# A change to a kernel

A Trainium2 kernel in raw Bass. Each change is traced through the code before it is run; then its result is given, and at the end why.

## The inputs

From the reference program:

~~~python
kernel_name = 'mk_decoder_postln_d2_seqx_r4_2741c6'
~~~

The reference program's inputs, by name, type and shape:

~~~text
x: float32 [2, 1024, 256]
ctx_1024: float32 [2, 77, 256]
L0_attn_q_w1: float32 [256, 1024]
L0_attn_q_b1: float32 [1024]
L0_attn_q_w2: float32 [1024, 256]
L0_attn_q_b2: float32 [256]
L0_attn_k_w1: float32 [256, 1024]
L0_attn_k_b1: float32 [1024]
L0_attn_k_w2: float32 [1024, 256]
L0_attn_k_b2: float32 [256]
L0_attn_v_w1: float32 [256, 1024]
L0_attn_v_b1: float32 [1024]
L0_attn_v_w2: float32 [1024, 256]
L0_attn_v_b2: float32 [256]
L0_attn_proj_w: float32 [256, 256]
L0_attn_proj_b: float32 [256]
L0_xattn_Wq: float32 [1024, 256]
L0_xattn_Wk: float32 [256, 256]
L0_xattn_Wv: float32 [256, 256]
L0_xattn_Wo: float32 [256, 1024]
L0_ffn_gate_w: float32 [8, 256]
L0_ffn_w_gate: float32 [8, 256, 352]
L0_ffn_w_up: float32 [8, 256, 352]
L0_ffn_w_down: float32 [8, 352, 256]
L0_ffn_sw_gate: float32 [256, 704]
L0_ffn_sw_up: float32 [256, 704]
L0_ffn_sw_down: float32 [704, 256]
L1_attn_ln_w: float32 [256]
L1_attn_ln_b: float32 [256]
L1_attn_w_slow: float32 [256, 3088]
L1_attn_w_out: float32 [1024, 256]
L1_xattn_w_concat: float32 [256, 256]
L1_ffn_w1_w: float32 [1024, 256]
L1_ffn_w1_s: float32 [1024]
L1_ffn_w2_w: float32 [1024, 256]
L1_ffn_w2_s: float32 [1024]
L1_ffn_h1_w: float32 [1024, 1024]
L1_ffn_h1_s: float32 [1024]
L1_ffn_h2_w: float32 [1024, 1024]
L1_ffn_h2_s: float32 [1024]
L1_ffn_w3_w: float32 [256, 1024]
L1_ffn_w3_s: float32 [256]
~~~

## The kernel

This version passes the check below. Parts that the changes do not touch are left out, as marked.

~~~python
from contextlib import ExitStack
import concourse.bass as bass
from concourse import mybir
F32 = mybir.dt.float32
F32R = mybir.dt.float32r
ALU = mybir.AluOpType
ACT = mybir.ActivationFunctionType
AX = mybir.AxisListType
P = 128
B, N, D = 2, 1024, 256
T = B * N
NT = T // P
# ... lines 13 to 15 left out
GW = T // G
NH = 16
HD = D // NH
HID = 1024
KH = HID // P
S = 77
FL = NH * S
FB = -(-FL // P)
E, F = 8, 352
NE = E + 2
EPS = 1e-5
ds = bass.ds
class Ctx:
    def __init__(self, nc, stack):
        self.nc, self.stack = nc, stack
    def sb(self, name, shape, dt=F32):
        return self.stack.enter_context(self.nc.sbuf_tensor(name, shape, dt))
    def ps(self, name, shape, dt=F32):
        return self.stack.enter_context(self.nc.psum_tensor(name, shape, dt))
    def sems(self, *names):
        return [self.stack.enter_context(self.nc.semaphore(n)) for n in names]
def ring(per_loop, i, j, depth):
    return per_loop * i + max(0, j - depth + 1)
def self_attention_qkv(nc, glob, w, scr):
    with ExitStack() as stack:
# ... lines 41 to 48 left out
        full = c.sb("qkv_full", [P, GW])
# ... lines 50 to 52 left out
        loaded, h_ready, h_done, o_ready, o_done, parts_ready, st0, st1 = c.sems(
            "a_loaded", "a_h_ready", "a_h_done", "a_o_ready", "a_o_done", "a_parts_ready", "a_st0", "a_st1")
        stored = [st0, st1]
        V = glob["V"]
        NLOAD = 16 * 12
        with nc.Block() as block:
            @block.sync
            def _(sp):
# ... lines 61 to 66 left out
                sp.dma_start(b2v[:], w["b2v"].to_broadcast([P, D])).then_inc(loaded, 16)
                sp.dma_start(glob["X"][:], w["x"].rearrange("(t p) d -> p t d", p=P)).then_inc(glob["x_loaded"], 16)
                with sp.Fori(0, B) as b:
                    for half in range(2):
                        for j in range(4):
                            br, mt = j // 2, j % 2
                            sp.wait_ge(parts_ready, 8 * b + 4 * half + j + 1)
                            sp.dma_start(
                                scr["qk"][br, :, ds(b * D + mt * P, P), half * 512:half * 512 + 512]
# ... lines 76 to 80 left out
            def _(pe):
                pe.wait_ge(loaded, NLOAD)
                with pe.Fori(0, G) as t:
                    def up(br):
                        for m in range(KH):
                            j = br * KH + m
                            pe.wait_ge(h_done, ring(3 * KH, t, j, 4))
                            for k in range(KD):
                                mm = pe.matmul(hb[:, j % 4], w1[:, br, k, m * P:m * P + P],
                                               xT[:, k, ds(t * GW, GW)], start=k == 0, stop=k == KD - 1)
                            mm.then_inc(h_ready, 1)
                    def down(br):
                        pe.wait_ge(h_done, 3 * KH * t + (br + 1) * KH)
                        for u in range(2 if br < 2 else GT):
                            j = 2 * br + u
                            pe.wait_ge(o_done, ring(8, t, j, 2))
                            for k in range(KH):
                                if br < 2:
                                    mm = pe.matmul(ob[:, j % 2], w2[:, br, k, u * P:u * P + P],
                                                   hid[:, br, k], start=k == 0, stop=k == KH - 1)
                                else:
                                    mm = pe.matmul(ob[:, j % 2, 0:D], hid[:, br, k, u * P:u * P + P],
                                                   w2[:, br, k], start=k == 0, stop=k == KH - 1)
                            mm.then_inc(o_ready, 1)
# ... lines 105 to 110 left out
            @block.scalar
            def _(act):
                act.wait_ge(loaded, NLOAD)
                with act.Fori(0, G) as t:
                    for j in range(3 * KH):
                        br, m = j // KH, j % KH
                        act.wait_ge(h_ready, 3 * KH * t + j + 1)
                        act.activation(hid[:, br, m], hb[:, j % 4], ACT.Gelu,
                                       bias=b1[:, br, m:m + 1]).then_inc(h_done, 1)
            @block.vector
            def _(dve):
                dve.memset(V[:, :, :, HD:HD + 1], 1.0)
                dve.wait_ge(loaded, NLOAD)
                with dve.Fori(0, G) as t:
                    for j in range(8):
                        if j < 4:
                            br, mt = j // 2, j % 2
                            dve.drain()
                            dve.wait_ge(o_ready, 8 * t + j + 1)
                            dve.tensor_scalar(full[:], ob[:, j % 2], b2[:, br, mt:mt + 1], None,
                                              ALU.add).then_inc(o_done, 1)
                            dve.drain()
                            dve.wait_ge(stored[j % 2], 16 * (2 * t + j // 2))
                            dve.tensor_copy(parts[:, j % 2, 0], full[:])
                            dve.drain()
                            dve.tensor_tensor(parts[:, j % 2, 1], full[:], parts[:, j % 2, 0].bitcast(F32),
                                              ALU.subtract).then_inc(parts_ready, 1)
                        else:
                            dve.wait_ge(o_ready, 8 * t + j + 1)
                            v = V[:, ds(t * GT + j - 4, 1), :, 0:HD].rearrange("p a h d -> p (a h) d")
                            dve.tensor_tensor(v, ob[:, j % 2, 0:D].rearrange("p (h d) -> p h d", h=NH),
                                              b2v[:].rearrange("p (h d) -> p h d", h=NH),
                                              ALU.add).then_inc(o_done, 1)
            @block.gpsimd
            def _(pool):
                pool.memset(glob["ident"][:], 0.0)
                pool.drain()
                pool.affine_select(out=glob["ident"][:], in_=glob["ident"][:], compare_op=ALU.not_equal,
                                   fill=1.0, base=0, pattern=[[-1, P]], channel_multiplier=1)
                pool.memset(glob["mhalf"][:], -0.5)
# ... lines 151 to 165 stand in the diff
        nmp = c.sb("at_nmp", [NQ, 2, P], F32R)
        outT = c.sb("at_outT", [P, 512])
        rc = c.sb("at_rc", [P, 4])
        s1 = c.ps("at_s1", [P, 2, 512])
        s2 = c.ps("at_s2", [P, 2, 512])
# ... lines 171 to 192 stand in the diff
                sp.wait_ge(const_ready, 1)
                def load(n, p):
                    for part in range(2):
                        for k in (part, part + 2):
                            sp.dma_start(qs[k * HD:(k + 1) * HD, p].bitcast(F32),
                                         scr["qk"][0, part, ds(n * HD, HD), :]).then_inc(ld[p], 16)
                        for k in (2 * part, 2 * part + 1):
                            sp.dma_start(ks[k * HD:(k + 1) * HD, p].bitcast(F32),
                                         scr["qk"][1, part, ds(n * HD, HD), :]).then_inc(ld[p], 16)
                    sp.dma_start(qs[4 * HD:KR, p].bitcast(F32), zero[:].bitcast(F32)).then_inc(ld[p], 16)
                def maxima(n, p):
                    sp.wait_ge(nmp_ready, n + 1)
# ... lines 205 to 234 stand in the diff
                def turn_out(n, qh):
                    pe.wait_ge(out_ready, 2 * n + qh + 1)
                    pe.wait_ge(to_done, 2 * n + qh)
                    for st in range(4):
                        t = pe.transpose(to[:, st * P:st * P + P], outT[:, st * P:st * P + P], ident[:])
                    t.then_inc(to_ready, 1)
                def values(n, p, s):
                    qh, kt = s // NQ, s % NQ
                    pe.wait_ge(p_ready, 16 * n + s + 1)
                    if s == 0:
# ... lines 245 to 293 stand in the diff
                    dve.wait_ge(s1_ready, 16 * n + u + 1)
                    dve.reduce_max(mx[:, u // 2, u % 2:u % 2 + 1], s1[:, u % 2], AX.X).then_inc(s1_done, 1)
# ... lines 296 to 305 stand in the diff
                    dve.drain()
                    dve.tensor_tensor(nmp[:, 1], nmT[:], nmp[:, 0].bitcast(F32), ALU.subtract)\
# ... lines 308 to 357 stand in the diff
        pe.wait_ge(s["tb_done"], ring(per, g, k, 2))
        for st in range(GT):
            t = pe.transpose(tb[:, k, st * P:st * P + P], xs[:, st, k * P:k * P + P], ident[:])
        t.then_inc(s["tb_ready"], 1)
def stage_group(pool, s, g, xs, src, per=2):
    pool.wait_ge(s["tb_ready"], per * g)
    pool.tensor_copy(xs[:], src[:, ds(g * GT, GT), :]).then_inc(s["xs_ready"], 1)
def rstd_group(pool, s, n, mv, rstd, glob, k):
    eps, mhalf = glob["eps"], glob["mhalf"]
    pool.wait_ge(s["mv_ready"], n)
    pool.tensor_tensor(rstd[:], mv[:, :, 1], eps[:].to_broadcast([P, k]), ALU.add)
    pool.drain()
    pool.tensor_tensor(rstd[:], rstd[:], mhalf[:].to_broadcast([P, k]), ALU.pow).then_inc(s["rstd_ready"], 1)
def stats(dve, s, r, st6, mv, k):
    dve.drain()
    for i in range(k):
        dve.bn_stats(st6[:, i], r(i))
    dve.drain()
    for i in range(k):
        a = dve.bn_aggr(mv[:, i], st6[:, i])
    a.then_inc(s["mv_ready"], 1)
def attention_out(nc, glob, w):
    with ExitStack() as stack:
        c = Ctx(nc, stack)
        xs = c.sb("c_xs", [P, GT, D])
        xT = c.sb("c_xT", [P, KD, GW])
        pw = c.sb("c_pw", [P, KD, D])
        pb = c.sb("c_pb", [P, D])
        r = c.sb("c_r", [P, GT, D])
        st6 = c.sb("c_st6", [P, GT, 6])
        mv = c.sb("c_mv", [P, GT, 2])
        rstd = c.sb("c_rstd", [P, GT])
        tb = c.ps("c_tb", [P, 2, 512])
        acc = c.ps("c_acc", [P, 4, 512])
        names = ["loaded", "xs_ready", "tb_ready", "tb_done", "acc_ready", "acc_done", "mv_ready", "rstd_ready"]
        s = dict(zip(names, c.sems(*["c_" + n for n in names])))
        X, ident = glob["X"], glob["ident"]
        with nc.Block() as block:
            @block.sync
            def _(sp):
                sp.dma_start(pw[:], w["proj_w"].rearrange("(k p) n -> p k n", p=P)).then_inc(s["loaded"], 16)
                sp.dma_start(pb[:], w["proj_b"].to_broadcast([P, D])).then_inc(s["loaded"], 16)
            @block.gpsimd
            def _(pool):
                with pool.Fori(0, G) as g:
# ... lines 403 to 405 left out
            def _(pe):
                pe.wait_ge(s["loaded"], 32)
                with pe.Fori(0, G) as g:
                    turn_group(pe, s, g, xs, tb, ident)
                    pe.wait_ge(s["tb_done"], 2 * g + 2)
                    for st in range(GT):
                        pe.wait_ge(s["acc_done"], GT * g)
                        for k in range(KD):
                            mm = pe.matmul(acc[:, st, 0:D], xT[:, k, st * P:st * P + P], pw[:, k],
                                           start=k == 0, stop=k == KD - 1)
                        mm.then_inc(s["acc_ready"], 1)
            @block.scalar
            def _(act):
                with act.Fori(0, G) as g:
# ... lines 420 to 423 left out
            def _(dve):
                dve.wait_ge(s["loaded"], 32)
                with dve.Fori(0, G) as g:
                    dve.drain()
                    for st in range(GT):
                        dve.wait_ge(s["acc_ready"], GT * g + st + 1)
                        dve.tensor_tensor(r[:, st], acc[:, st, 0:D], pb[:], ALU.add).then_inc(s["acc_done"], 1)
                    dve.drain()
                    dve.tensor_tensor(r[:], r[:], X[:, ds(g * GT, GT), :], ALU.add)
                    stats(dve, s, lambda i: r[:, i], st6, mv, GT)
                    dve.wait_ge(s["rstd_ready"], g + 1)
                    for st in range(GT):
                        dve.tensor_scalar(X[:, ds(g * GT + st, 1), :].rearrange("p a d -> p (a d)"), r[:, st],
                                          mv[:, st, 0:1], rstd[:, st:st + 1], ALU.subtract, ALU.mult)
def cross_attention(nc, glob, w, scr, first):
    tag = "e" if first else "h"
    scale = 64.0 ** -0.5 if first else float(HD) ** -0.5
    with ExitStack() as stack:
# ... lines 442 to 445 left out
        BS = B * S
        LAST = FL - (FB - 1) * P
        with ExitStack() as inner:
            d = Ctx(nc, inner)
            cT = d.sb(tag + "_cT", [P, KD, BS])
            loaded, kv_ready, kv_done, m_ready, m_done, o_ready, o_done, stored, back, zeroed = d.sems(
                *[tag + "p_" + n for n in ("loaded", "kv_ready", "kv_done", "m_ready", "m_done", "o_ready",
                                           "o_done", "stored", "back", "zeroed")])
            if first:
# ... lines 455 to 459 left out
                vstage = d.sb("e_vstage", [S, B, NH, D])
# ... lines 461 to 465 left out
                with nc.Block() as block:
# ... lines 467 to 482 left out
                    def _(pe):
                        pe.wait_ge(loaded, 80)
                        for kv, wt in enumerate((wk, wv)):
                            for mt in range(KD):
                                for k in range(KD):
                                    mm = pe.matmul(kvb[:, kv, mt * BS:(mt + 1) * BS], wt[:, k, mt * P:mt * P + P],
                                                   cT[:, k], start=k == 0, stop=k == KD - 1)
                            mm.then_inc(kv_ready, 1)
                        pe.wait_ge(kv_done, 2)
                        for rt in range(KH):
                            for half in range(2):
# ... lines 494 to 498 left out
                                for k in range(KD):
                                    mm = pe.matmul(mb[:, half, k * BS:(k + 1) * BS], wq[rows, rt, k * P:k * P + P],
                                                   kvT[rows, 0, tile], start=True, stop=True)
                                mm.then_inc(m_ready, 1)
                                if j >= 4:
                                    pe.wait_ge(o_done, j - 3)
                                for b in range(B):
                                    mm = pe.matmul(vb[0:S, 2 * (rt % 2) + half, b * D:(b + 1) * D],
                                                   kvT[rows, 1, tile, b * S:(b + 1) * S], wo[rows, rt],
                                                   start=True, stop=True)
                                mm.then_inc(o_ready, 1)
# ... lines 510 to 530 left out
            else:
                wc = d.sb("h_wc", [P, KD, D])
                vb = d.ps("h_vb", [P, 2, 512])
                with nc.Block() as block:
                    @block.sync
                    def _(sp):
                        sp.dma_start(wc[:], w["WcT"].rearrange("(k p) n -> p k n", p=P)).then_inc(loaded, 16)
                        sp.wait_ge(zeroed, 1)
                        for h in range(NH):
                            r0 = (h % 8) * HD
                            sp.dma_start(keys[r0:r0 + HD, :, h // 8, h * S:(h + 1) * S],
                                         w["ctxT"][h * HD:(h + 1) * HD].rearrange("r (b s) -> r b s", b=B))\
# ... lines 543 to 552 left out
                    def _(pe):
                        pe.wait_ge(loaded, 16 * (NH + 1))
                        for j in range(B * FB):
# ... lines 556 to 559 left out
                            for k in range(KD):
                                mm = pe.matmul(vb[0:rows, j % 2, 0:D], keys[:, b, k, blk * P:blk * P + rows],
                                               wc[:, k], start=k == 0, stop=k == KD - 1)
                            mm.then_inc(o_ready, 1)
# ... lines 564 to 568 left out
        mx = c.sb(tag + "_mx", [P, 2, NH])
        sm = c.sb(tag + "_sm", [P, 2, NH])
# ... lines 571 to 576 left out
        names = ["xs_ready", "tb_ready", "tb_done", "s_ready", "d_ready", "e_ready", "p_ready",
                 "acc_ready", "acc_done", "mv_ready", "rstd_ready"]
        s = dict(zip(names, c.sems(*[tag + "_" + n for n in names])))
# ... lines 580 to 586 left out
        with nc.Block() as block:
            @block.gpsimd
            def _(pool):
                with pool.Fori(0, G) as g:
# ... lines 591 to 593 left out
            def _(pe):
                with pe.Fori(0, G) as g:
                    b = g // 2
                    def scores(st):
                        pe.wait_ge(s["d_ready"], GT * g + st)
                        for group in products:
                            for i, (a, z, k) in enumerate(group):
                                mm = pe.matmul(sc[:, a:z], xT[:, k, st * P:st * P + P],
                                               keys[:, ds(b, 1), k, a:z].rearrange("p a n -> p (a n)"),
                                               start=i == 0, stop=i == len(group) - 1)
                        mm.then_inc(s["s_ready"], 1)
# ... lines 605 to 607 left out
                    for st in range(GT):
                        if st < GT - 1:
                            scores(st + 1)
                        pe.wait_ge(s["p_ready"], GT * g + st + 1)
                        for q in range(NB3):
                            j = KD + NB3 * st + q
                            pe.wait_ge(s["tb_done"], ring(PER, g, j, 2))
# ... lines 615 to 620 left out
                        pe.wait_ge(s["acc_done"], ring(GT, g, st, 2))
                        for blk in range(FB):
                            rows = P if blk < FB - 1 else LAST
                            mm = pe.matmul(acc[:, st % 2, 0:D], pT[0:rows, blk],
                                           vals[0:rows, ds(b, 1), blk].rearrange("p a n -> p (a n)"),
                                           start=blk == 0, stop=blk == FB - 1)
                        mm.then_inc(s["acc_ready"], 1)
            @block.scalar
            def _(act):
                with act.Fori(0, G) as g:
# ... lines 631 to 633 left out
                    def exps(st):
                        act.wait_ge(s["d_ready"], GT * g + st + 1)
                        act.activation(pr[:, st % 2], pr[:, st % 2], ACT.Exp, scale=scale)\
                           .then_inc(s["e_ready"], 1)
                    exps(0)
                    for st in range(GT):
                        if st < GT - 1:
                            exps(st + 1)
                        for q in range(NB3):
# ... lines 643 to 647 left out
                            else:
                                full = (FB - 1) % 4
                                act.copy(pT[:, 4 * q:FB - 1], tb[:, j % 2, 0:full * P]
                                         .rearrange("p (a n) -> p a n", n=P))
                                act.copy(pT[0:LAST, FB - 1], tb[0:LAST, j % 2, full * P:full * P + P])\
                                   .then_inc(s["tb_done"], 1)
            @block.vector
            def _(dve):
                with dve.Fori(0, G) as g:
                    def shift(st):
# ... lines 658 to 662 left out
                        dve.tensor_tensor(pr[:, q].rearrange("p (h s) -> p h s", s=S),
                                          sc[:, 0:FL].rearrange("p (h s) -> p h s", s=S),
                                          mx[:, q].rearrange("p (h a) -> p h a", a=1).to_broadcast([P, NH, S]),
                                          ALU.subtract).then_inc(s["d_ready"], 1)
                    def norm(st):
# ... lines 668 to 670 left out
                        dve.tensor_reduce(sm[:, q], e, AX.X, ALU.add)
                        dve.drain()
                        dve.reciprocal(sm[:, q], sm[:, q])
                        dve.drain()
                        dve.tensor_tensor(e, e, sm[:, q].rearrange("p (h a) -> p h a", a=1)
                                          .to_broadcast([P, NH, S]), ALU.mult).then_inc(s["p_ready"], 1)
                    def residual(st):
                        dve.wait_ge(s["acc_ready"], GT * g + st + 1)
                        dve.tensor_tensor(r[:, st], acc[:, st % 2, 0:D],
                                          X[:, ds(g * GT + st, 1), :].rearrange("p a d -> p (a d)"),
                                          ALU.add).then_inc(s["acc_done"], 1)
# ... lines 682 to 691 left out
                    for st in range(GT):
                        dve.tensor_scalar(X[:, ds(g * GT + st, 1), :].rearrange("p a d -> p (a d)"), r[:, st],
                                          mv[:, st, 0:1], rstd[:, st:st + 1], ALU.subtract, ALU.mult)
def mixture_of_experts(nc, glob, w):
    FT = -(-F // P)
    FP = [min(P, F - P * i) for i in range(FT)]
    with ExitStack() as stack:
        c = Ctx(nc, stack)
        xs = c.sb("f_xs", [P, GT, D])
        XT = c.sb("f_XT", [P, KD, T])
# ... lines 702 to 728 left out
        s = dict(zip(names, c.sems(*["f_" + n for n in names])))
# ... lines 730 to 732 left out
        with nc.Block() as block:
            @block.sync
            def _(sp):
                def load(e, p):
                    sp.dma_start(wgu[:, p], w["w_gu"][ds(e, 1)].rearrange("a u (k p) f -> p (a u) k f", p=P))\
                      .then_inc(wl[p], 16)
                    sp.dma_start(wd[:, p, 0:FT - 1], w["w_dn"][ds(e, 1), 0:(FT - 1) * P]
                                 .rearrange("a (k p) d -> p (a k) d", p=P)).then_inc(wl[p], 16)
                    sp.dma_start(wd[0:FP[-1], p, FT - 1], w["w_dn"][ds(e, 1), (FT - 1) * P:F]
                                 .rearrange("a p d -> p (a d)")).then_inc(wl[p], 16)
# ... lines 743 to 750 left out
            def _(pool):
# ... lines 752 to 758 left out
                with pool.Fori(0, NE // 2) as i:
                    for p in range(2):
                        e = 2 * i + p
                        pool.wait_ge(s["acc_done"], NT * e)
                        pool.tensor_copy(ce[:, p:p + 1], comb[:, ds(e, 1)]).then_inc(s["ce_ready"], 1)
# ... lines 764 to 766 left out
            def _(pe):
                pe.wait_ge(s["loaded"], 16)
                with pe.Fori(0, G) as g:
# ... lines 770 to 772 left out
                    for k in range(KD):
                        mm = pe.matmul(acc[0:E, 0], gw[:, k], XT[:, k, ds(g * GW, GW)], start=k == 0,
                                       stop=k == KD - 1)
                    mm.then_inc(s["l_ready"], 1)
# ... lines 777 to 780 left out
                with pe.Fori(0, NE // 2) as i:
                    for p in range(2):
                        e = 2 * i + p
                        def up(g):
                            for hm in range(FT):
                                j = FT * g + hm
                                pe.wait_ge(s["h_done"], ring(HPE, e, j, 2))
                                if j == 0:
                                    pe.wait_ge(wl[p], 48 * (i + 1))
                                for u in range(2):
                                    for k in range(KD):
                                        mm = pe.matmul(gu[0:FP[hm], j % 2, u],
# ... lines 793 to 795 left out
                                mm.then_inc(s["gu_ready"], 1)
                        def down(g):
                            pe.wait_ge(s["h_done"], HPE * e + FT * (g + 1))
                            for st in range(GT):
                                pe.wait_ge(s["acc_done"], ring(NT, e, GT * g + st, 2))
                                for hm in range(FT):
                                    mm = pe.matmul(acc[:, st % 2, 0:D], hid[0:FP[hm], g % 2, hm, st * P:st * P + P],
                                                   wd[0:FP[hm], p, hm], start=hm == 0, stop=hm == FT - 1)
                                mm.then_inc(s["acc_ready"], 1)
# ... lines 805 to 810 left out
            def _(act):
                with act.Fori(0, G) as g:
                    for k in range(KD):
                        act.wait_ge(s["tb_ready"], KD * g + k + 1)
                        act.copy(XT[:, k, ds(g * GW, GW)], tb[:, k]).then_inc(s["tb_done"], 1)
                    act.wait_ge(s["sub_ready"], 2 * g + 2)
                    act.activation(pe_[:], lg[:], ACT.Exp).then_inc(s["exp_ready"], 1)
                with act.Fori(0, NE) as e:
                    for j in range(HPE):
                        act.wait_ge(s["gu_ready"], HPE * e + j + 1)
                        act.wait_ge(s["h_done"], ring(HPE, e, j, 2))
# ... lines 822 to 824 left out
            def _(dve):
# ... lines 826 to 839 left out
                with dve.Fori(0, G) as g:
# ... lines 841 to 849 left out
                    dve.tensor_tensor(lg[:], tmp[:], wide(m0), ALU.subtract).then_inc(s["sub_ready"], 1)
# ... lines 851 to 880 left out
                    dve.tensor_tensor(comb[:, 0:E, ds(g * GT, GT)].rearrange("p e s -> p s e"), hot1[:], hot2[:],
                                      ALU.add).then_inc(s["x_ready"], 1)
                with dve.Fori(0, NE // 2) as i:
                    for p in range(2):
                        e = 2 * i + p
                        def hidden(g):
                            for hm in range(FT):
# ... lines 888 to 890 left out
                                dve.tensor_tensor(hid[0:n, g % 2, hm], sg[0:n, j % 2], gu[0:n, j % 2, 1],
                                                  ALU.mult).then_inc(s["h_done"], 1)
                        def add_up(g):
                            if g == 0:
                                dve.wait_ge(s["ce_ready"], e + 1)
                            for st in range(GT):
                                t = g * GT + st
                                dve.wait_ge(s["acc_ready"], NT * e + t + 1)
                                dve.scalar_tensor_tensor(out=X[:, t], in0=acc[:, st % 2, 0:D],
                                                         scalar=ce[:, p, t:t + 1], in1=X[:, t], op0=ALU.mult,
                                                         op1=ALU.add).then_inc(s["acc_done"], 1)
# ... lines 902 to 912 left out
def delta_rule(nc, glob, w):
# ... lines 914 to 916 left out
    with ExitStack() as stack:
# ... lines 918 to 946 left out
        s = dict(zip(names, c.sems(*["g_" + n for n in names])))
# ... lines 948 to 950 left out
        with nc.Block() as block:
            @block.sync
            def _(sp):
# ... lines 954 to 956 left out
                sp.dma_start(lnw[:], w["ln_w"].to_broadcast([P, D])).then_inc(s["loaded"], 16)
                sp.dma_start(lnb[:], w["ln_b"].to_broadcast([P, D])).then_inc(s["loaded"], 16)
            @block.gpsimd
            def _(pool):
                def dot_products(p):
                    pool.wait_ge(s["qk_ready"], p + 1)
                    q0, k0, q1, k1 = qk[:, 0, 0], qk[:, 0, 1], qk[:, 1, 0], qk[:, 1, 1]
                    for i, (a, b) in enumerate(((k0, q0), (k0, k1), (k0, q1), (k1, q1))):
                        pool.tensor_tensor(prod[:, i], a, b, ALU.mult).then_inc(s["prod_ready"], 1)
# ... lines 966 to 979 left out
            def _(pe):
                def project(p):
# ... lines 982 to 989 left out
                    for j in range(2 * CH):
# ... lines 991 to 999 left out
                        for k in range(KD):
                            mm = pe.matmul(ch[:, j % 3, 0:width], hT[:, tm, k], ws[:, k, q * 512:q * 512 + width],
                                           start=k == 0, stop=k == KD - 1)
                        mm.then_inc(s["ch_ready"], 1)
                def project_out(p):
# ... lines 1005 to 1012 left out
                    for tm in range(2):
                        pe.wait_ge(s["tb_done"], 4 * p + 2 * tm + 2)
                        pe.wait_ge(s["acc_done"], 2 * p)
                        for k in range(KH):
                            mm = pe.matmul(acc[:, tm, 0:D], oT[:, tm, k], wo[:, k], start=k == 0, stop=k == KH - 1)
# ... lines 1018 to 1133 left out
def gated_mlp(nc, glob, w, y):
    with ExitStack() as stack:
# ... lines 1136 to 1157 left out
        with nc.Block() as block:
# ... lines 1159 to 1178 left out
            def _(pe):
                pe.wait_ge(s["loaded"], NL)
                with pe.Fori(0, G) as g:
                    turn_group(pe, s, g, xs, tb, ident)
                    pe.wait_ge(s["tb_done"], 2 * g + 2)
                    for m in range(KH):
                        pe.wait_ge(s["ab_done"], ring(KH, g, m, 2))
                        for i in range(2):
                            for k in range(KD):
                                mm = pe.matmul(hb[:, 2 * (m % 2) + i], wab[:, i, k, m * P:m * P + P], xT[:, k],
                                               start=k == 0, stop=k == KD - 1)
                        mm.then_inc(s["ab_ready"], 1)
                    for layer in range(2):
# ... lines 1192 to 1195 left out
                        for m in range(KH):
                            pe.wait_ge(s["h_done"], ring(2 * KH, g, KH * layer + m, 4))
                            for k in range(KH):
                                mm = pe.matmul(hb[:, m % 4], wh[:, layer, k, m * P:m * P + P], h[:, layer, k],
# ... lines 1200 to 1202 left out
                    for st in range(GT):
                        pe.wait_ge(s["acc_done"], ring(GT, g, st, 2))
                        for k in range(KH):
                            mm = pe.matmul(acc[:, st % 2, 0:D], h[:, 0, k, st * P:st * P + P], w3[:, k],
# ... lines 1207 to 1209 left out
            def _(act):
                act.wait_ge(s["loaded"], NL)
                with act.Fori(0, G) as g:
# ... lines 1213 to 1220 left out
                    for layer in range(2):
                        for m in range(KH):
                            act.wait_ge(s["h_ready"], 2 * KH * g + KH * layer + m + 1)
                            act.activation(h[:, 1 - layer, m], hb[:, m % 4], ACT.Gelu,
                                           scale=sc[:, 2 + layer, m:m + 1]).then_inc(s["h_done"], 1)
# ... lines 1226 to 1256 left out
            glob["V"] = ca.sb("V", [P, NT, NH, HD + 1])
# ... lines 1258 to 1321 left out
~~~

## The check

Each version is built for the chip and then run in the instruction-level simulator with its race detector on. The run must end, and the outputs must be finite and agree with the reference within bounds. A version can fail by a data race, a semaphore race, a deadlock, NaN or inf, wrong values, a read of memory that it has not written, or a refusal by the build. The simulator fills memory that was never written with NaN and refuses most reads of bytes that still belong to an earlier tile. The race detector takes semaphore waits and drains, with what follows from them, as order. Queue order serves between TensorE's matmuls and transposes, except in the row-tile case below; on another engine it does not order a compute instruction's write after an earlier compute instruction's read, whatever the distance. It also counts as data races, when nothing orders them, two engines on one PSUM bank and 32-partition quadrant, reads included; two matmuls from different row tiles of one tiling mode into one bank and quadrant; and two Pool instructions in which different Q7 cores both read or both write the same 16 partitions, the cores being counted from each operand's start partition. A wait on an engine's compute instruction covers its earlier compute instructions. Most reads of SBUF or PSUM bytes last written under another tensor's name are refused, padding included.

## Change 1, to the kernel above

~~~diff
--- before.py
+++ after.py
@@ -151,15 +151,24 @@
                 pool.memset(glob["eps"][:], EPS)
 def self_attention_heads(nc, glob, scr):
     NQ = N // P
+    VR = 66
+    SB = 4
+    LAG = 3
     KR = 4 * HD + 2
     NLD = 16 * 9
     with ExitStack() as stack:
         c = Ctx(nc, stack)
-        qs = c.sb("at_qs", [KR, 2, N], F32R)
-        ks = c.sb("at_ks", [KR, 2, N], F32R)
+        qs = c.sb("at_qs", [KR, SB, N], F32R)
+        ks = c.sb("at_ks", [KR, SB, N], F32R)
         zero = c.sb("at_zero", [2, N], F32R)
-        vs = c.sb("at_vs", [P, 2, NQ, HD + 1])
-        probs = c.sb("at_probs", [P, 2, NQ, 512])
+        vs = c.sb("at_vs", [P, 2, NQ - 1, VR], F32R)
+        vs7 = c.sb("at_vs7", [P, 2, VR])
+        pfull = c.sb("at_pfull", [P, NQ - 1, 512])
+        pfull7 = c.sb("at_pfull7", [P, 2, 512])
+        phi = c.sb("at_phi", [P, 2, NQ - 1, 512], F32R)
+        plo = c.sb("at_plo", [P, 2, NQ - 1, 512], F32R)
+        olo = c.sb("at_olo", [P, 4, HD + 1])
+        osum = c.sb("at_osum", [P, 4, HD + 1])
         mx = c.sb("at_mx", [P, NQ, 2])
         nm = c.sb("at_nm", [P, NQ])
         nmT = c.sb("at_nmT", [NQ, P])
@@ -171,22 +180,26 @@
         pv = c.ps("at_pv", [P, 2, 512])
         tm = c.ps("at_tm", [P, 512])
         to = c.ps("at_to", [P, 512])
-        (ld0, ld1, mrow0, mrow1, s1_ready, s1_done, s2_ready, p_ready, v_ready, pv_ready, out_ready, to_ready,
-         to_done, nm_ready, tm_ready, nmp_ready, const_ready) = c.sems(
-            "b_ld0", "b_ld1", "b_mrow0", "b_mrow1", "b_s1_ready", "b_s1_done", "b_s2_ready", "b_p_ready",
+        ld = c.sems(*[f"b_ld{i}" for i in range(SB)])
+        mrow = c.sems(*[f"b_mrow{i}" for i in range(SB)])
+        (s1_ready, s1_done, s2_ready, p_ready, v_ready, pv_ready, out_ready, to_ready,
+         to_done, nm_ready, tm_ready, nmp_ready, const_ready, lo_pool, lo_dve) = c.sems(
+            "b_s1_ready", "b_s1_done", "b_s2_ready", "b_p_ready",
             "b_v_ready", "b_pv_ready", "b_out_ready", "b_to_ready", "b_to_done", "b_nm_ready", "b_tm_ready",
-            "b_nmp_ready", "b_const_ready")
-        ld, mrow = [ld0, ld1], [mrow0, mrow1]
+            "b_nmp_ready", "b_const_ready", "b_lo_pool", "b_lo_dve")
         V, ATT, ident = glob["V"], glob["ATT"], glob["ident"]
         NB = B * NH
         def heads(eng, one):
-            one(0, 0, True, False)
-            one(1, 1, True, True)
-            with eng.Fori(1, NB // 2 - 1) as i:
-                one(2 * i, 0, True, True)
-                one(2 * i + 1, 1, True, True)
-            one(NB - 2, 0, True, True)
-            one(NB - 1, 1, False, True)
+            for n in range(SB - 1):
+                one(n, n)
+            with eng.Fori(0, NB // SB - 1) as i:
+                for k in range(SB):
+                    one(SB * i + SB - 1 + k, (SB - 1 + k) % SB)
+            one(NB - 1, SB - 1)
+        def last(n):
+            return isinstance(n, int) and n == NB - 1
+        def of_head(n, q):
+            return n // SB if isinstance(n, int) else (n - q) // SB
         with nc.Block() as block:
             @block.sync
             def _(sp):
@@ -205,30 +218,41 @@
                     for part in range(2):
                         sp.dma_start(qs[4 * HD + part:4 * HD + part + 1, p].bitcast(F32)
                                      .rearrange("a (q r) -> a q r", r=P), nmp[:, part, :].bitcast(F32)).then_inc(mrow[p], 16)
-                load(0, 0)
-                load(1, 1)
+                for n in range(SB):
+                    load(n, n)
                 maxima(0, 0)
-                with sp.Fori(0, NB // 2 - 1) as i:
-                    for p in range(2):
-                        n = 2 * i + p
-                        maxima(n + 1, 1 - p)
+                with sp.Fori(0, NB // SB - 1) as i:
+                    for q in range(SB):
+                        n = SB * i + q
+                        maxima(n + 1, (q + 1) % SB)
                         sp.wait_ge(s2_ready, 16 * (n + 1))
-                        load(n + 2, p)
-                maxima(NB - 1, 1)
+                        load(n + SB, q)
+                for n in range(NB - SB, NB - 1):
+                    maxima(n + 1, (n + 1) % SB)
             @block.tensor
             def _(pe):
                 pe.wait_ge(const_ready, 1)
-                def score_rows(n, p, u):
+                def score_rows(n, q, u):
                     qt, kh = u // 2, u % 2
                     if u == 0:
-                        pe.wait_ge(ld[p], NLD * (n // 2 + 1))
+                        pe.wait_ge(ld[q], NLD * (of_head(n, q) + 1))
                     if isinstance(n, int) and n == 0:
                         if u >= 2:
                             pe.wait_ge(s1_done, u - 1)
                     else:
                         pe.wait_ge(s1_done, 16 * n + u - 1)
-                    pe.matmul(s1[:, u % 2], qs[:, p, qt * P:qt * P + P], ks[:, p, kh * 512:kh * 512 + 512],
+                    pe.matmul(s1[:, u % 2], qs[:, q, qt * P:qt * P + P], ks[:, q, kh * 512:kh * 512 + 512],
                               start=True, stop=True).then_inc(s1_ready, 1)
+                def score_cols(n, q, s):
+                    qh, kt = s // NQ, s % NQ
+                    if s == 0:
+                        pe.wait_ge(mrow[q], 32 * (of_head(n, q) + 1))
+                    if not (isinstance(n, int) and n == 0):
+                        pe.wait_ge(p_ready, 16 * n + s - 1)
+                    elif s >= 2:
+                        pe.wait_ge(p_ready, s - 1)
+                    pe.matmul(s2[:, s % 2], ks[:, q, kt * P:kt * P + P], qs[:, q, qh * 512:qh * 512 + 512],
+                              start=True, stop=True).then_inc(s2_ready, 1)
                 def turn_maxima(n):
                     pe.wait_ge(nm_ready, n + 1)
                     pe.transpose(tm[0:NQ, 0:P], nm[:], ident[:]).then_inc(tm_ready, 1)
@@ -245,49 +269,64 @@
                         pe.wait_ge(v_ready, n + 1)
                     if kt == 0:
                         pe.wait_ge(out_ready, 2 * n)
-                    mm = pe.matmul(pv[0:HD + 1, qh], vs[:, p, kt], probs[:, qh, kt], start=kt == 0,
-                                   stop=kt == NQ - 1)
                     if kt == NQ - 1:
-                        mm.then_inc(pv_ready, 1)
-                def one(n, p, nxt, prev):
-                    for s in range(16):
-                        qh, kt = s // NQ, s % NQ
-                        if s == 0:
-                            pe.wait_ge(mrow[p], 32 * (n // 2 + 1))
-                        pe.wait_ge(p_ready, ring(16, n, s, 2))
-                        pe.matmul(s2[:, s % 2], ks[:, p, kt * P:kt * P + P], qs[:, p, qh * 512:qh * 512 + 512],
-                                  start=True, stop=True).then_inc(s2_ready, 1)
-                        if nxt and 4 <= s < 12:
-                            score_rows(n + 1, 1 - p, 2 * (s - 4))
-                            score_rows(n + 1, 1 - p, 2 * (s - 4) + 1)
-                        if s >= 2:
-                            values(n, p, s - 2)
-                        if s == 3 and prev:
+                        pe.matmul(pv[0:VR, qh], vs7[:, p], pfull7[:, qh], start=False, stop=True)\
+                          .then_inc(pv_ready, 1)
+                    else:
+                        pe.matmul(pv[0:VR, qh], vs[:, p, kt], phi[:, qh, kt], start=kt == 0, stop=False)
+                        if kt == 0:
+                            pe.wait_ge(lo_dve, 2 * n + qh + 1)
+                        else:
+                            pe.wait_ge(lo_pool, 6 + 12 * n + 6 * qh + kt)
+                        pe.matmul(pv[0:VR, qh], vs[:, p, kt], plo[:, qh, kt], start=False, stop=False)
+                def one(n, q):
+                    nq = (q + 1) % SB
+                    for s in range(LAG, 16 + LAG):
+                        if s < 16:
+                            score_cols(n, q, s)
+                        elif not last(n):
+                            score_cols(n + 1, nq, s - 16)
+                        if s < 12 and not last(n):
+                            for u in range(16 * (s - 3) // 9, 16 * (s - 2) // 9):
+                                score_rows(n + 1, nq, u)
+                        values(n, q % 2, s - LAG)
+                        if s == 5 and not (isinstance(n, int) and n == 0):
                             turn_out(n - 1, 1)
-                        if s == 12:
+                        if s == 13 and not last(n):
+                            turn_maxima(n + 1)
+                        if s == 14:
                             turn_out(n, 0)
-                        if s == 13 and nxt:
-                            turn_maxima(n + 1)
-                    values(n, p, 14)
-                    values(n, p, 15)
                 for u in range(16):
                     score_rows(0, 0, u)
                 turn_maxima(0)
+                for u in range(LAG):
+                    score_cols(0, 0, u)
                 heads(pe, one)
                 turn_out(NB - 1, 1)
             @block.scalar
             def _(act):
+                act.preload_act_table(ACT.Exp)
                 with act.Fori(0, NB) as n:
-                    act.wait_ge(pv_ready, 2 * n)
                     for s in range(16):
+                        qh, kt = s // NQ, s % NQ
+                        full = pfull7[:, qh] if kt == NQ - 1 else pfull[:, kt]
+                        if kt == 0:
+                            act.wait_ge(pv_ready, 2 * n + qh)
+                            act.wait_ge(lo_dve, 2 * n + qh)
+                        elif kt < NQ - 1:
+                            act.wait_ge(lo_pool, 12 * n + 6 * qh + kt)
                         act.wait_ge(s2_ready, 16 * n + s + 1)
-                        act.activation(probs[:, s // NQ, s % NQ], s2[:, s % 2], ACT.Exp,
-                                       scale=float(HD) ** -0.5).then_inc(p_ready, 1)
+                        a = act.activation(full, s2[:, s % 2], ACT.Exp, scale=float(HD) ** -0.5)
+                        if kt < NQ - 1:
+                            a = act.activation(phi[:, qh, kt], s2[:, s % 2], ACT.Exp, scale=float(HD) ** -0.5)
+                        a.then_inc(p_ready, 1)
             @block.vector
             def _(dve):
                 dve.memset(zero[:].bitcast(mybir.dt.uint32), 0)
                 dve.memset(ks[4 * HD:KR].bitcast(F32), 1.0)
                 dve.memset(outT[:], 0.0)
+                dve.memset(vs[:].bitcast(F32), 0.0)
+                dve.memset(vs7[:], 0.0)
                 dve.drain()
                 dve.memset(rc[:], 0.0).then_inc(const_ready, 1)
                 def row_max(n, u):
@@ -296,10 +335,11 @@
                 def head_max(n):
                     dve.drain()
                     dve.tensor_reduce(nm[:], mx[:], AX.X, ALU.max, negate=True).then_inc(nm_ready, 1)
-                def split_max(n, p):
+                def split_max(n, q):
                     dve.drain()
                     dve.wait_ge(tm_ready, n + 1)
-                    dve.wait_ge(mrow[1 - p], 32 * ((n + p) // 2))
+                    if q or not isinstance(n, int):
+                        dve.wait_ge(mrow[(q - 1) % SB], 32 * (of_head(n, q) + (1 if q else 0)))
                     dve.tensor_copy(nmT[:], tm[0:NQ, 0:P])
                     dve.drain()
                     dve.tensor_copy(nmp[:, 0], nmT[:])
@@ -308,50 +348,74 @@
                        .then_inc(nmp_ready, 1)
                 def copy_out(n, qh):
                     dve.drain()
-                    dve.wait_ge(pv_ready, 2 * n + qh + 1)
-                    dve.tensor_copy(outT[0:HD + 1], pv[0:HD + 1, qh]).then_inc(out_ready, 1)
+                    dve.wait_ge(pv_ready, 2 * n + qh + 2)
+                    dve.tensor_copy(outT[0:VR], pv[0:VR, qh]).then_inc(out_ready, 1)
                 def normalise(n, qh):
                     dve.wait_ge(to_ready, 2 * n + qh + 1)
                     o = to[:].rearrange("p (s d) -> p s d", d=P)
-                    dve.reciprocal(rc[:].rearrange("p (s d) -> p s d", d=1), o[:, :, HD:HD + 1])
+                    dve.tensor_copy(olo[:], o[:, :, 32:32 + HD + 1])
+                    dve.drain()
+                    dve.tensor_tensor(osum[:], o[:, :, 0:HD + 1], olo[:], ALU.add).then_inc(to_done, 1)
+                    dve.drain()
+                    dve.reciprocal(rc[:].rearrange("p (s d) -> p s d", d=1), osum[:, :, HD:HD + 1])
                     dve.drain()
                     dve.tensor_tensor(ATT[:, ds((n // NH) * NQ + qh * 4, 4), ds((n % NH) * HD, HD)],
-                                      o[:, :, 0:HD], rc[:].rearrange("p (s d) -> p s d", d=1)
-                                      .to_broadcast([P, 4, HD]), ALU.mult).then_inc(to_done, 1)
-                def one(n, p, nxt, prev):
-                    if prev:
+                                      osum[:, :, 0:HD], rc[:].rearrange("p (s d) -> p s d", d=1)
+                                      .to_broadcast([P, 4, HD]), ALU.mult)
+                def low_part(n, qh):
+                    dve.wait_ge(p_ready, 16 * n + NQ * qh + 1)
+                    dve.tensor_tensor(plo[:, qh, 0], pfull[:, 0], phi[:, qh, 0].bitcast(F32), ALU.subtract)\
+                       .then_inc(lo_dve, 1)
+                def take_v(n, p):
+                    dve.drain()
+                    if not (isinstance(n, int) and n < 2):
+                        dve.wait_ge(pv_ready, 2 * n - 1)
+                    v = V[:, ds((n // NH) * NQ, NQ), ds(n % NH, 1), :].rearrange("p k a d -> p k (a d)")
+                    dve.tensor_copy(vs[:, p, :, 0:HD + 1], v[:, 0:NQ - 1])
+                    dve.tensor_copy(vs7[:, p, 0:HD + 1], v[:, NQ - 1])
+                    dve.drain()
+                    dve.tensor_tensor(vs[:, p, :, 32:32 + HD + 1], v[:, 0:NQ - 1],
+                                      vs[:, p, :, 0:HD + 1].bitcast(F32), ALU.subtract).then_inc(v_ready, 1)
+                def one(n, q):
+                    low_part(n, 0)
+                    if not (isinstance(n, int) and n == 0):
                         copy_out(n - 1, 1)
+                    if last(n):
                         normalise(n - 1, 1)
-                    if nxt:
-                        for u in range(12):
-                            row_max(n + 1, u)
-                    copy_out(n, 0)
-                    if nxt:
-                        for u in range(12, 16):
-                            row_max(n + 1, u)
-                        head_max(n + 1)
+                        low_part(n, 1)
+                        copy_out(n, 0)
+                        normalise(n, 0)
+                        return
+                    take_v(n + 1, (q + 1) % 2)
+                    for u in range(16):
+                        if u == 3 and not (isinstance(n, int) and n == 0):
+                            normalise(n - 1, 1)
+                        if u == 10:
+                            low_part(n, 1)
+                        if u == 14:
+                            copy_out(n, 0)
+                        row_max(n + 1, u)
+                    head_max(n + 1)
+                    split_max(n + 1, (q + 1) % SB)
                     normalise(n, 0)
-                    if nxt:
-                        split_max(n + 1, 1 - p)
                 for u in range(16):
                     row_max(0, u)
                 head_max(0)
+                take_v(0, 0)
                 split_max(0, 0)
                 heads(dve, one)
                 copy_out(NB - 1, 1)
                 normalise(NB - 1, 1)
             @block.gpsimd
             def _(pool):
-                def take(n, p):
-                    pool.tensor_copy(vs[:, p].rearrange("p k d -> p k d"),
-                                     V[:, ds((n // NH) * NQ, NQ), ds(n % NH, 1), :]
-                                     .rearrange("p k a d -> p k (a d)")).then_inc(v_ready, 1)
-                take(0, 0)
-                take(1, 1)
-                with pool.Fori(1, NB // 2) as i:
-                    for p in range(2):
-                        pool.wait_ge(pv_ready, 4 * i + 2 * p - 2)
-                        take(2 * i + p, p)
+                pool.sem_inc(lo_pool, 6)
+                pool.sem_inc(pv_ready, 1)
+                with pool.Fori(0, NB) as n:
+                    for qh in range(2):
+                        for kt in range(1, NQ - 1):
+                            pool.wait_ge(p_ready, 16 * n + NQ * qh + kt + 1)
+                            pool.tensor_tensor(plo[:, qh, kt], pfull[:, kt], phi[:, qh, kt].bitcast(F32),
+                                               ALU.subtract).then_inc(lo_pool, 1)
 def turn_group(pe, s, g, xs, tb, ident, used=0, per=2):
     pe.wait_ge(s["xs_ready"], g + 1)
     for k in range(KD):
~~~

### Trace

1. Hunks in order.
 - Allocation: `qs`/`ks` go from 2 to `SB = 4` slots. `vs` becomes `[P,2,7,66]` F32R. New names are `vs7`, `pfull`, `pfull7`, `phi`, `plo`, `olo`, `osum`; `probs` goes.
 - Semaphores: `ld` and `mrow` become four each, `lo_pool` and `lo_dve` are new, `heads` is rewritten, and `last`, `of_head` are new.
 - Sync: four loads up front and load distance 4.
 - Tensor: `score_rows` uses slot q, `score_cols` is split out, and `values` runs `LAG = 3` behind with three kinds of matmul.
 - Scalar: two activations per tile, one where kt = 7.
 - Vector: new memsets, `low_part`, `take_v`, and `normalise` through `olo`/`osum`.
 - Gpsimd: `take` goes; two `sem_inc` and the `plo` subtraction arrive.

2. Space per partition: qs 16384, ks 16384, zero 4096, vs 3696, vs7 528, pfull 14336, pfull7 4096, phi 28672, plo 28672, small ones about 4.3 KB, so near 121 KB. The visible globals X, V and ATT add about 50 KB. That is well below 208 KiB. PSUM stays at s1 2, s2 2, pv 2, tm 1, to 1, which is 8 banks.

3. `heads`: n = 0,1,2 static; i = 0 gives n = 3,4,5,6 with q = 3,0,1,2; i = 6 ends at n = 30, q = 2; then `one(31, 3)`. Every q is n mod 4. `of_head(n + 1, nq)` at n = 4i+3, nq = 0 is i+1, which is right.

4. Sync. Are loads overwriting live slots? `load(n + SB, q)` follows `s2_ready >= 16*(n+1)`, after all column scores of head n, and the row scores come earlier on PE. n runs 0..27, so loads reach 31. The tail issues `maxima(29..31)`. `maxima` waits for `nmp_ready`, which follows the row maxima of that head, so the zero rows were already read. Counts: 9 DMAs give 144 per load, 2 give 32 per `mrow`. Closed.

5. `nmp` overwrite: `split_max(n, q)` waits on `mrow[(q-1)%4]`. For n = 5, q = 1 the value is 32*2 on slot 0, which is head 4. For n = 4, q = 0 it is 32*1 on slot 3, which is head 3. Head 0 needs none. Right.

6. `pv_ready` has two incrementers: `pool.sem_inc(pv_ready, 1)` and the kt = 7 matmul. Can a wait for 1 (`act`, n = 0, qh = 1) be met by either? The first matmul increment follows `pe.wait_ge(lo_pool, 6 + kt)` up to 12, which only Pool subtractions issued after both `sem_inc` lines can reach. PE's wait on Pool's subtractions covers Pool's earlier `sem_inc`, so Pool's increment is always first. Closed. `lo_pool` is Pool's alone, `lo_dve` is Vector's alone.

7. Offsets: real groups done = `pv_ready` - 1. ACT at (n, qh) waits 2n+qh, so 2n+qh-1 groups: that covers group 2(n-1)+qh, the last reader of `phi[:, qh]`, `plo[:, qh]` and `pfull7[:, qh]`. Pool and `low_part` write `plo` after `p_ready` of a tile past that wait, so they inherit it.
 - `pfull[:, kt]` is single. ACT waits `lo_pool >= 12n+6qh+kt`, meaning 12n+6(qh-1)+kt subtractions, exactly the previous half's kt. At n = 0, qh = 0 the preset 6 lets kt up to 6 through. For kt = 0 `lo_dve >= 2n+qh` does it.
 - PE waits 6+12n+6qh+kt for `plo` kt, and 2n+qh+1 for kt 0. Both name the right subtraction.
 - `p_ready` sits on the tile's last activation and covers the first read of s2. `score_cols` waits 16n+s-1, which frees tile s-2.

8. `vs`: `take_v(n)` waits `pv_ready >= 2n-1`, i.e. 2n-2 groups, so heads up to n-2 are finished and slot n%2 is free. n = 0,1 are fresh, their memsets drained. `v_ready` is on the last write, past a drain covering both copies. Columns 17..31 and 49..65 hold zeros from the memset, and PE waits `const_ready`. So no NaN enters the 66 output rows.

9. Deadlock: walk a middle head. PE's s = 3..11 issue row scores 0 | 1,2 | 3,4 | 5,6 | 7 | 8,9 | 10,11 | 12,13 | 14,15.
 - Vector begins with `low_part(n,0)` (tile 0, scored in the previous body) and `copy_out(n-1,1)`, whose 2n groups end with the previous body.
 - Before `u == 3`, row maxima 0..2 are done. PE's `turn_out(n-1,1)` at s = 5 lies behind row score 4, which needs exactly those three. It proceeds, and `normalise(n-1,1)` is met.
 - At `u == 10`, `low_part(n,1)` needs tile 8, scored at s = 8. PE gets there with row scores up to 9. ACT tile 8 needs groups through head n-1 and `lo_dve` 2n+1, both present. PE first needs `lo_dve` 2n+2 at s = 11; row scores 12,13 at s = 10 need maxima 10,11, available after `low_part`.
 - At `u == 14`, `copy_out(n,0)` needs group 2n+1, closed by `values(n,7)` at s = 10. Row scores 14,15 need maxima 12,13. Fine.
 - `turn_maxima(n+1)` at s = 13 precedes `score_cols(n+1,0)` at s = 16, with `split_max` and `maxima` between. SP then waits only on `s2_ready` already passed.
 - `turn_out(n,0)` at s = 14 needs `to_done >= 2n`, given at `u == 3`.

10. Ends. First: `score_cols(0,0,2)` waits `p_ready >= 1`, and ACT tile 0 needs zeros only. Last: Vector goes `low_part(31,0)`, `copy_out(30,1)`, `normalise(30,1)`, `low_part(31,1)`, `copy_out`, `normalise`. PE reaches `turn_out(30,1)` at s = 5 without Vector's row maxima, and `values(31,8)` has its `lo_dve`. No cycle.

11. Vector's own hazards. `olo` rewrite: a drain stands after its last reader. `osum` and `rc`: the drain after the `olo` copy covers the previous ATT read. `outT`: `copy_out` starts with a drain, and the previous `to_ready` was always waited by an intervening `normalise`. `to_done` now sits on the `osum` add, the last read of `to`; afterwards only SBUF is read. `mx`, `nm`, `nmT`: `split_max` opens with a drain and follows `tm_ready`.

12. PSUM banks: PE opens pv groups of head n after `out_ready >= 2n`, so both previous banks are copied. `copy_out` waits 2n+qh+2, i.e. its own group complete. PE may be in the other bank. The start flag clears three quadrants and all the group's matmuls write the same 66 partitions.

13. Legality and values. `osum` add takes one PSUM input and one SBUF input. Pool touches only SBUF. ACT and Pool writing F32R are new, as is an F32 matmul finishing an F32R group; both accumulate as fp32 in PSUM, and the Trainium skill states no bar. High plus low parts of both operands restore near-fp32 products; rows 0..16 plus 32..48 give their sum, with the ones column giving the denominator (its low part is 0). kt = 7 uses full fp32 with zero low columns. `preload_act_table` and `sem_inc` rest on the builder; the printed lines do not decide them.

14. Weighing: the riskiest access is ACT's reuse of single-buffered `pfull`, closed by `act.wait_ge(lo_pool, 12 * n + 6 * qh + kt)`; next is the shared `pv_ready`, closed by PE's `lo_pool` wait. No fault was found, so the forecast is a pass, with residual risk in builder rules for F32R.

Verdict before the run: it passes the check (chance of passing: 82 in 100).

### Result

The version passed the check.

## Why change 1 passed

A near version deadlocked:

~~~text
DeadlockException: Deadlock detected!
simulate(): machine quiescent with 25 timeline(s) still parked — deadlock:
  core 0 I-1013: parked on SemWait { wait: SyncWait { sync_type: semaphore, id: 118, ant_name: Some("b_s1_done"), wait_mode: sem_ge_imm, wait_value: Some(33), wait_reg: None }, receive_overhead_ns: 29 }
  core 0 I-2360: parked on SemWait { wait: SyncWait { sync_type: semaphore, id: 119, ant_name: Some("b_s2_ready"), wait_mode: sem_ge_reg, wait_value: None, wait_reg: Some("Activation_tmp_2357") }, receive_overhead_ns: 8 }
[cut]
~~~

From that version to this one:

~~~diff
--- before.py
+++ after.py
@@ -381,6 +381,6 @@
                     if not (isinstance(n, int) and n == 0):
                         copy_out(n - 1, 1)
+                    if last(n):
                         normalise(n - 1, 1)
-                    if last(n):
                         low_part(n, 1)
                         copy_out(n, 0)
@@ -389,4 +389,6 @@
                     take_v(n + 1, (q + 1) % 2)
                     for u in range(16):
+                        if u == 3 and not (isinstance(n, int) and n == 0):
+                            normalise(n - 1, 1)
                         if u == 10:
                             low_part(n, 1)
~~~

The easiest place to break was the loop between the tensor and vector queues. `turn_out(n - 1, 1)` is issued at s = 5, behind row scores 0 to 4 of head n + 1. Row score 4 waits for `s1_done` at 16(n + 1) + 3, so row maxima 0, 1 and 2 must come first. In the passing version `if u == 3 and not (isinstance(n, int) and n == 0):` calls `normalise(n - 1, 1)` after exactly those three, so its wait for `to_ready` at 2n can be met.

The near version called `normalise(n - 1, 1)` directly after `copy_out(n - 1, 1)`, before any `row_max(n + 1, u)`. At n = 1 the vector queue then waits for `to_ready` at 2. The tensor queue meets row score u = 2 of head 2 at s = 4, which waits for 32 + 2 - 1 = 33. The message shows that value: `b_s1_done`, `wait_value: Some(33)`. Only 32 maxima exist, and the 33rd sits behind the vector wait. The wait on `b_s2_ready` is likely the scalar queue, starved in turn. The vector wait itself is not printed. The deciding rule, from the code, is that each queue issues in order, so a wait must not stand before the increments its producer needs. The last head issues no row scores, so `if last(n):` can call `normalise` at once.

The trace in hindsight. The forecast was right. Step 9 decided it: it listed the row scores per s, placed `turn_out` behind row score 4, and matched that to the three maxima before `u == 3`. Recounted, the floors 0, 1, 3, 5, 7, 8, 10, 12, 14, 16 give its list, and 33 in the near run fits its wait formula. Step 13 rested on the builder for `preload_act_table`, `sem_inc` and the F32R operands; the pass settles that build and simulator accept them. It also settles the doubt over the two incrementers of `pv_ready`, which step 6 had closed by the `lo_pool` wait. The space total was an estimate with part of the globals unprinted, and the build accepted it. Behaviour on a chip is not run.

To carry over. When a change moves a waiting step among the per-tile work of a software-pipelined queue, find the instruction that posts its semaphore, list what that queue must issue before it, and check that the waiting queue has already supplied every increment those need.
